# A change to a kernel

A Trainium2 kernel in Tile for eight cores. Each change is traced through the code before it is run; then its result is given, and at the end why.

## The inputs

From the reference program:

~~~python
kernel_name = 'mk_recurrent_d1_jaxref_r4_6bab86'
~~~

The reference program's inputs, by name, type and shape, before any split over the cores:

~~~text
L0_attn_x: bfloat16 [2, 2048, 256]
L0_attn_in_proj_w: bfloat16 [1024, 256]
L0_attn_conv_w: bfloat16 [512, 4]
L0_attn_conv_b: bfloat16 [512]
L0_attn_x_proj_w: bfloat16 [48, 512]
L0_attn_dt_proj_w: bfloat16 [512, 16]
L0_attn_dt_proj_b: bfloat16 [512]
L0_attn_A_log: bfloat16 [512, 16]
L0_attn_D: bfloat16 [512]
L0_attn_out_proj_w: bfloat16 [256, 512]
L0_attn_mlp_w1: bfloat16 [1024, 256]
L0_attn_mlp_w2: bfloat16 [256, 1024]
L0_ffn_gate_w: bfloat16 [256, 8]
L0_ffn_gate_b: bfloat16 [8]
L0_ffn_w1: bfloat16 [8, 256, 1024]
L0_ffn_b1: bfloat16 [8, 1024]
L0_ffn_w2: bfloat16 [8, 1024, 256]
L0_ffn_b2: bfloat16 [8, 256]
~~~

## The kernel

This version passes the check below.

~~~python
import numpy as np
import ml_dtypes
import concourse.bass as bass
from concourse import mybir
BF = mybir.dt.bfloat16
F32 = mybir.dt.float32
ACT = mybir.ActivationFunctionType
ALU = mybir.AluOpType
NJ = 4
TB = 64
TC = 512
EPS_LN = 1e-5
EPS_RMS = 1.1920929e-07
GROUPS = [list(range(8))]
def input_shard_spec():
    return {"L0_attn_A_log": (("core_b", "hbm"), None)}
def _constants():
    ident = np.eye(128)
    sel = np.zeros((128, 4, 32))
    mask = np.zeros((128, 4, 8))
    sele = np.zeros((128, 8, 128))
    for c in range(8):
        for s in range(16):
            for j in range(4):
                sel[c * 16 + s, j, c * 4 + j] = 1.0
    for d in range(128):
        m = d % 32
        mask[d, m % 4, m // 4] = -1.0
    for e in range(8):
        sele[e, e, :] = 1.0
    ones = np.ones((128, 128))
    parts = [ident, ones, sel.reshape(128, -1), mask.reshape(128, -1), sele.reshape(128, -1)]
    return np.concatenate(parts, axis=1).astype(ml_dtypes.bfloat16)
def kernel(tc, ins, outs):
    nc = tc.nc
    out = outs[0]
    g = lambda n: ins["L0_" + n]
    x_d = g("attn_x")
    pid = nc.sync.partition_id()
    V, S, G, T = nc.vector, nc.scalar, nc.gpsimd, nc.tensor
    cst_np = _constants()
    cst_d = nc.inline_tensor(cst_np, name="cst_tab")
    hm_np = np.ones((8, 24, 1), np.float32)
    hm_np[0, 0:6] = 0.0
    hm_d = nc.inline_tensor(hm_np, name="halo_tab")
    from contextlib import ExitStack
    es = ExitStack()
    with es:
        W = es.enter_context(tc.sbuf_pool(name="w", bufs=1))
        K = es.enter_context(tc.sbuf_pool(name="keep", bufs=1))
        H = es.enter_context(tc.sbuf_pool(name="head", bufs=2))
        M = es.enter_context(tc.sbuf_pool(name="scan", bufs=2))
        P = es.enter_context(tc.psum_pool(name="mm", bufs=3))
        PD = es.enter_context(tc.psum_pool(name="pd", bufs=2))
        PY = es.enter_context(tc.psum_pool(name="py", bufs=1))
        es.enter_context(tc.manual_schedule())
        def mmps(shape, dt=F32):
            return P.tile(shape, dt, name="mm", tag="mm")
        S.preload_act_table_set("natural_log_exp_and_others")
        xt = K.tile([128, NJ, 256], BF, name="xt")
        xv = x_d.rearrange("b (j u) c -> b u j c", j=NJ)
        for b in range(2):
            nc.sync.dma_start(out=xt[b * TB:(b + 1) * TB, 0:1, :], in_=xv[b, bass.ds(pid * TB, TB), 0:1, :])
        xh0 = K.tile([6, 256], BF, name="xh0")
        xhr = K.tile([18, 256], BF, name="xhr")
        off0 = (pid * TB + (TC - 3)) % TC
        for b in range(2):
            nc.sync.dma_start(out=xh0[b * 3:b * 3 + 3, :], in_=x_d[b, bass.ds(off0, 3), :])
        cst = W.tile([128, 416], BF, name="cst")
        sele_t = W.tile([128, 1024], BF, name="sele_t")
        nc.scalar.dma_start(out=cst[:], in_=cst_d[:, 0:416])
        ident = cst[:, 0:128]
        ones = cst[:, 128:256]
        sel = cst[:, 256:384].rearrange("p (j m) -> p j m", j=4)
        maskj = cst[:, 384:416]
        sele = sele_t[:].rearrange("p (e m) -> p e m", e=8)
        stage = W.tile([128, 7168], BF, name="stage", tag="stage")
        win_n = stage[:, 0:2048].rearrange("p (a b) -> p a b", a=8)
        winv = g("attn_in_proj_w").rearrange("(k p) c -> p k c", p=128)
        nc.scalar.dma_start(out=win_n[:, 0:4, :], in_=winv[:, 0:4, :])
        cw = W.tile([128, 4, 5], BF, name="cw")
        nc.gpsimd.dma_start(out=cw[:, :, 0:4], in_=g("attn_conv_w").rearrange("(k p) c -> p k c", p=128))
        nc.gpsimd.dma_start(out=cw[:, :, 4:5], in_=g("attn_conv_b").rearrange("(k p o) -> p k o", p=128, o=1))
        hmask = K.tile([6, 1], F32, name="hmask")
        nc.sync.dma_start(out=hmask[:], in_=hm_d[bass.ds(pid, 1), 0:6, :].rearrange("a p o -> (a p) o"))
        xpw_n = W.tile([48, 512], BF, name="xpw_n")
        nc.scalar.dma_start(out=xpw_n[:], in_=g("attn_x_proj_w")[:, :])
        dtw_n = W.tile([128, 4, 16], BF, name="dtw_n")
        nc.gpsimd.dma_start(out=dtw_n[:], in_=g("attn_dt_proj_w").rearrange("(k p) c -> p k c", p=128))
        dtw = W.tile([17, 512], BF, name="dtw")
        nc.gpsimd.dma_start(out=dtw[16:17, :], in_=g("attn_dt_proj_b").rearrange("(o d) -> o d", o=1))
        alog = W.tile([128, 16], BF, name="alog")
        nc.gpsimd.dma_start(out=alog[:], in_=g("attn_A_log")[:, :])
        nc.sync.dma_start(out=win_n[:, 4:8, :], in_=winv[:, 4:8, :])
        for b in range(2):
            nc.sync.dma_start(out=xt[b * TB:(b + 1) * TB, 1:NJ, :], in_=xv[b, bass.ds(pid * TB, TB), 1:NJ, :])
        for j in range(1, NJ):
            for b in range(2):
                r0 = ((j - 1) * 2 + b) * 3
                nc.sync.dma_start(out=xhr[r0:r0 + 3, :], in_=x_d[b, bass.ds(pid * TB + (j * TC - 3), 3), :])
        gww = W.tile([128, 2, 8], BF, name="gww")
        nc.gpsimd.dma_start(out=gww[:], in_=g("ffn_gate_w").rearrange("(k p) e -> p k e", p=128))
        gb = W.tile([128, 8], BF, name="gb")
        nc.gpsimd.dma_start(out=gb[:], in_=g("ffn_gate_b").rearrange("(o e) -> o e", o=1).to_broadcast([128, 8]))
        Dv = W.tile([128, 4], BF, name="Dv")
        nc.gpsimd.dma_start(out=Dv[:].unsqueeze(2), in_=g("attn_D").rearrange("(k p o) -> p k o", p=128, o=1))
        b1p = W.tile([128, 1024], BF, name="b1p")
        b2p = W.tile([128, 256], BF, name="b2p")
        V.memset(b1p[:], 0.0)
        V.memset(b2p[:], 0.0)
        nc.sync.dma_start(out=sele_t[:], in_=cst_d[:, 416:1440])
        nc.sync.dma_start(out=b1p[0:8, :], in_=g("ffn_b1")[:, :])
        nc.sync.dma_start(out=b2p[0:8, :], in_=g("ffn_b2")[:, :])
        w1, w2 = [None] * 8, [None] * 8
        def load_expert(e):
            w1[e] = W.tile([128, 2, 1024], BF, name="w1", bufs=3)
            w2[e] = W.tile([128, 8, 256], BF, name="w2", bufs=3)
            nc.sync.dma_start(out=w1[e][:], in_=g("ffn_w1")[e].rearrange("(k p) h -> p k h", p=128))
            nc.sync.dma_start(out=w2[e][:], in_=g("ffn_w2")[e].rearrange("(k p) d -> p k d", p=128))
        wo_n = stage[:, 2048:3072].rearrange("p (a b) -> p a b", a=2)
        m1_n = stage[:, 3072:5120].rearrange("p (a b) -> p a b", a=8)
        m2_n = stage[:, 5120:7168].rearrange("p (a b) -> p a b", a=2)
        def stats(src, n, mv, i):
            st = K.tile([n, 6], F32, name="st", bufs=2)
            V.bn_stats(st[0:n, :], src)
            V.bn_aggr(mv[0:n, i, :], st[0:n, :])
        def rstd(mv, rr):
            V.tensor_scalar(rr[:, :, 0], mv[:, :, 1], EPS_LN, None, ALU.add)
            V.tensor_scalar(rr[:, :, 1], mv[:, :, 1], 1.0 + EPS_RMS, EPS_RMS * EPS_LN, ALU.mult, ALU.add)
            f = rr[:].rearrange("p a b -> p (a b)")
            S.activation(f, f, ACT.Ln)
            S.activation(f, f, ACT.Exp, scale=-0.5)
        mv0 = K.tile([128, 2, 2], F32, name="mv0")
        rr0 = K.tile([128, 2, 2], F32, name="rr0")
        mvr = K.tile([128, 4, 2], F32, name="mvr")
        rrr = K.tile([128, 4, 2], F32, name="rrr")
        V.memset(mv0[:], 1.0)
        V.memset(mvr[:], 1.0)
        mean = [mv0[:, 0, 0:1]] + [mvr[:, i, 0:1] for i in range(3)]
        rs1 = [rr0[:, 0, 0:1]] + [rrr[:, i, 0:1] for i in range(3)]
        rs2 = [rr0[:, 0, 1:2]] + [rrr[:, i, 1:2] for i in range(3)]
        xr = K.tile([128, NJ, 2, 2, TB + 3], BF, name="xr")
        xn = K.tile([128, NJ, 256], BF, name="xn")
        lgr = K.tile([128, NJ, 8], F32, name="lgr")
        xnT = K.tile([128, 2, NJ, 128], BF, name="xnT")
        zs = K.tile([128, NJ, 4, 128], BF, name="zs")
        xdz = K.tile([128, NJ, 4, 128], BF, name="xdz")
        R = [None] * NJ
        winT = W.tile([128, 2, 1024], BF, name="winT")
        diag = W.tile([128, 20, 128], BF, name="diag")
        def win_half(h):
            ps = mmps([128, 2, 512], BF)
            for k in range(2):
                for m in range(4):
                    T.transpose(ps[:, k, m * 128:(m + 1) * 128], win_n[:, 4 * h + m, k * 128:(k + 1) * 128], ident)
            S.copy(winT[:, 0, h * 512:(h + 1) * 512], ps[:, 0, :])
            (V.tensor_copy if h == 0 else S.copy)(winT[:, 1, h * 512:(h + 1) * 512], ps[:, 1, :])
        def diag_part(eng, m):
            eng.tensor_tensor(
                diag[:, 5 * m:5 * m + 5, :], ident.unsqueeze(1).to_broadcast([128, 5, 128]),
                cw[:, m, :].unsqueeze(2).to_broadcast([128, 5, 128]), ALU.mult)
        stats(xt[:, 0, :], 128, mv0, 0)
        stats(xh0[:], 6, mv0, 1)
        rstd(mv0, rr0)
        V.tensor_mul(rr0[0:6, 1, 1:2], rr0[0:6, 1, 1:2], hmask[:])
        xrn = H.tile([128, 256], BF, name="xrn")
        V.tensor_scalar(xrn[:], xt[:, 0, :], mean[0], rs2[0], ALU.subtract, ALU.mult)
        xhn = K.tile([18, 256], BF, name="xhn")
        V.tensor_scalar(xhn[0:6, :], xh0[:], mv0[0:6, 1, 0:1], rr0[0:6, 1, 1:2], ALU.subtract, ALU.mult)
        win_half(0)
        ps = mmps([128, 2, 128 + 8], BF)
        for k in range(2):
            T.transpose(ps[:, k, 0:128], xrn[:, k * 128:(k + 1) * 128], ident)
            T.transpose(ps[:, k, 128:134], xhn[0:6, k * 128:(k + 1) * 128], ident[0:6, 0:6])
        for k in range(2):
            S.copy(xr[:, 0, k, :, 0:3], ps[:, k, 128:134].rearrange("p (b u) -> p b u", b=2))
        V.tensor_copy(xr[:, 0, :, :, 3:], ps[:, :, 0:128].rearrange("p k (b u) -> p k b u", b=2))
        diag_part(G, 2)
        diag_part(G, 3)
        diag_part(V, 0)
        diag_part(V, 1)
        xpd = W.tile([128, 4, 16], BF, name="xpd")
        xpB = W.tile([128, 4, 128], BF, name="xpB")
        xpC = W.tile([128, 4, 128], BF, name="xpC")
        aex = W.tile([128, 16], F32, name="aex")
        WA = W.tile([128, 4, 128], BF, name="WA")
        selF = W.tile([128, 8], F32, name="selF")
        def prep1():
            ps = mmps([128, 4, 48], BF)
            for m in range(4):
                T.transpose(ps[:, m, :], xpw_n[:, m * 128:(m + 1) * 128], ident[0:48, 0:48])
            S.copy(xpd[:], ps[:, :, 0:16])
            for t, o in ((xpB, 16), (xpC, 32)):
                (S.copy if o == 16 else V.tensor_copy)(
                    t[:].rearrange("p m (c s) -> p m c s", c=8),
                    ps[:, :, o:o + 16].unsqueeze(2).to_broadcast([128, 4, 8, 16]))
            ps = mmps([16, 512], BF)
            for m in range(4):
                T.transpose(ps[:, m * 128:(m + 1) * 128], dtw_n[:, m, :], ident)
            S.copy(dtw[0:16, :], ps[:])
        def prep1b():
            S.activation(aex[:], alog[:], ACT.Exp)
            V.tensor_tensor(
                WA[:].rearrange("p j (c s) -> p (j c) s", c=8),
                aex[:].unsqueeze(1).to_broadcast([128, 32, 16]),
                maskj.unsqueeze(2).to_broadcast([128, 32, 16]), ALU.mult)
        def sigm(pool, hps, n, tag):
            e = pool.tile([128, n], F32, name="e_" + tag)
            S.activation(e[:], hps, ACT.Exp, scale=-1.0)
            S.activation(e[:], e[:], ACT.Ln, bias=1.0)
            S.activation(e[:], e[:], ACT.Exp, scale=-1.0)
            return e
        def silu(pool, o, hps, n, tag):
            e = sigm(pool, hps, n, tag)
            V.tensor_tensor(o, hps, e[:], ALU.mult)
        def exchange(dst, src, pat, rep, stream):
            with tc.collective(replica_groups=GROUPS, shared_outs=[dst], sems=1, stream=stream) as cc:
                (recv,) = cc.sems
                kw = {"repeat": pat} if rep else {"rearrange": pat}
                inc = cc.remote_dma_broadcast_einops(dst, src, remote_sem=recv, **kw)
                cc.wait_inc(recv, inc, acquire=[dst])
        def pre_stats():
            for i in range(3):
                stats(xt[:, i + 1, :], 128, mvr, i)
            stats(xhr[:], 18, mvr, 3)
            rstd(mvr, rrr)
            V.tensor_scalar(xhn[:], xhr[:], mvr[0:18, 3, 0:1], rrr[0:18, 3, 1:2], ALU.subtract, ALU.mult)
            ps = mmps([128, 2, 32], BF)
            for k in range(2):
                T.transpose(ps[:, k, 0:18], xhn[:, k * 128:(k + 1) * 128], ident[0:18, 0:18])
            for k in range(2):
                S.copy(xr[:, 1:NJ, k, :, 0:3], ps[:, k, 0:18].rearrange("p (j b u) -> p j b u", j=3, b=2))
        def pre(j):
            src = xt[:, j, :]
            V.tensor_scalar(xn[:, j, :], src, mean[j], rs1[j], ALU.subtract, ALU.mult)
            if j > 0:
                xrn = H.tile([128, 256], BF, name="xrn")
                V.tensor_scalar(xrn[:], src, mean[j], rs2[j], ALU.subtract, ALU.mult)
            ps = mmps([128, 6, 128], BF)
            for k in range(2):
                if j > 0:
                    T.transpose(ps[:, k, :], xrn[:, k * 128:(k + 1) * 128], ident)
                T.transpose(ps[:, 2 + k, :], xn[:, j, k * 128:(k + 1) * 128], ident)
                T.transpose(ps[:, 4 + k, :], src[:, k * 128:(k + 1) * 128], ident)
            if j > 0:
                V.tensor_copy(xr[:, j, :, :, 3:], ps[:, 0:2, :].rearrange("p k (b u) -> p k b u", b=2))
            S.copy(xnT[:, :, j, :], ps[:, 2:4, :])
            xT = H.tile([128, 2, 128], BF, name="xT")
            S.copy(xT[:], ps[:, 4:6, :])
            yield
            ps = mmps([128, 8])
            for k in range(2):
                T.matmul(ps[:], xT[:, k, :], gww[:, k, :], start=k == 0, stop=k == 1)
            V.tensor_copy(lgr[:, j, :], ps[:])
            yield
        sw = W.tile([128, 8], F32, name="sw")
        gwT = W.tile([128, NJ, 128], BF, name="gwT")
        def gating():
            G.memset(gwT[:], 0.0)
            G.tensor_copy(selF[:], sele[:, :, 0])
            ps = mmps([128, 8])
            for k in range(2):
                T.matmul(ps[:], ones, gww[:, k, :], start=k == 0, stop=k == 1)
            V.tensor_copy(sw[:], ps[:])
            lg = K.tile([128, NJ, 8], F32, name="lg")
            m8 = K.tile([128, NJ, 8], F32, name="m8")
            for j in range(NJ):
                V.tensor_scalar(lg[:, j, :], sw[:], mean[j], None, ALU.mult)
                V.tensor_tensor(lg[:, j, :], lgr[:, j, :], lg[:, j, :], ALU.subtract)
                V.scalar_tensor_tensor(lg[:, j, :], lg[:, j, :], rs1[j], gb[:], ALU.mult, ALU.add)
                V.max(m8[:, j, :], lg[:, j, :])
            yield
            ex = K.tile([128, NJ, 8], F32, name="ex")
            sm = K.tile([128, NJ], F32, name="sm")
            V.tensor_tensor(ex[:], lg[:], m8[:, :, 0:1].to_broadcast([128, NJ, 8]), ALU.subtract)
            S.activation(ex[:].rearrange("p a b -> p (a b)"), ex[:].rearrange("p a b -> p (a b)"), ACT.Exp)
            yield
            V.tensor_reduce(sm[:], ex[:], mybir.AxisListType.X, ALU.add)
            V.reciprocal(sm[:], sm[:])
            gw = K.tile([128, NJ, 8], BF, name="gw")
            for j in range(NJ):
                V.scalar_tensor_tensor(ex[:, j, :], lg[:, j, :], m8[:, j, 1:2], ex[:, j, :], ALU.is_ge, ALU.mult)
                V.tensor_scalar(gw[:, j, :], ex[:, j, :], sm[:, j:j + 1], None, ALU.mult)
            yield
            ps = mmps([8, NJ, 128], BF)
            for j in range(NJ):
                T.transpose(ps[:, j, :], gw[:, j, :], ident)
            S.copy(gwT[0:8, :, :], ps[:])
            yield
        def head(j):
            first = j == 0
            xp = H.tile([128, 4, 2, TB + 3], BF, name="xp")
            for h in range(2):
                ps = mmps([128, 2, 2 * (TB + 3)])
                for mm in range(2):
                    m = 2 * h + mm
                    for k in range(2):
                        T.matmul(ps[:, mm, :], winT[:, k, m * 128:(m + 1) * 128],
                                 xr[:, j, k, :, :].rearrange("p b u -> p (b u)"), start=k == 0, stop=k == 1)
                (V.tensor_copy if first and h else S.copy)(
                    xp[:, 2 * h:2 * h + 2, :, :].rearrange("p m b u -> p m (b u)"), ps[:])
                if not first:
                    yield
            ps = mmps([128, 4, 128])
            for m in range(4):
                for k in range(4):
                    T.matmul(ps[:, m, :].rearrange("p (b u) -> p b u", b=2), diag[:, m * 5 + k, :], xp[:, m, :, k:k + TB], start=k == 0, stop=False)
                T.matmul(ps[:, m, :], diag[:, m * 5 + 4, :], ones, start=False, stop=True)
                if m == 1:
                    yield
            xc = H.tile([128, 4, 128], BF, name="xc")
            cps = ps[:].rearrange("p m t -> p (m t)")
            e = sigm(H, cps, 512, "h")
            if first:
                prep1()
            yield
            V.tensor_tensor(xc[:].rearrange("p m t -> p (m t)"), cps, e[:], ALU.mult)
            yield
            ps = mmps([128, 3, 128])
            for i, (wt, mo) in enumerate(((xpd, 16), (xpB, 128), (xpC, 128))):
                for m in range(4):
                    T.matmul(ps[0:mo, i, :], wt[:, m, :], xc[:, m, :], start=m == 0, stop=m == 3)
            dtl = H.tile([17, 128], BF, name="dtl")
            G.memset(dtl[:], 1.0)
            (V.tensor_copy if first else S.copy)(dtl[0:16, :], ps[0:16, 0, :])
            snd = H.tile([128, 2, 4, 4, TB], BF, name="snd", bufs=1)
            yield
            ps2 = mmps([128, 4, 128])
            for m in range(4):
                T.matmul(ps2[:, m, :], dtw[:, m * 128:(m + 1) * 128], dtl[:], start=True, stop=True)
            if first:
                prep1b()
            for b in range(2):
                S.copy(snd[:, b, :, 2:4, :],
                       ps[:, 1:3, b * TB:(b + 1) * TB].unsqueeze(1).to_broadcast([128, 4, 2, TB]))
            yield
            psf = ps2[:].rearrange("p m t -> p (m t)")
            av = H.tile([128, 512], F32, name="av", tag="e_h")
            S.activation(av[:], psf, ACT.Exp)
            (V if first else G).tensor_scalar(av[:], av[:], 1e15, None, ALU.min)
            yield
            S.activation(av[:], av[:], ACT.Ln, bias=1.0)
            yield
            V.tensor_tensor(snd[:, :, :, 0, :], ps2[:].rearrange("p q (b u) -> p b q u", b=2),
                            av[:].rearrange("p (q b u) -> p b q u", q=4, b=2), ALU.max)
            V.tensor_tensor(snd[:, :, :, 1, :], snd[:, :, :, 0, :], xc[:].rearrange("p q (b u) -> p b q u", b=2), ALU.mult)
            yield
            R[j] = M.tile([128, 8, 4, TB], BF, name="R", bufs=3)
            exchange(R[j][:].rearrange("p r k u -> p r (k u)"), snd[:].rearrange("p b q k u -> p (b q) (k u)"),
                     "R p S f -> S p R f", False, "a")
            yield
            ps = mmps([128, 4, 128])
            for m in range(4):
                for k in range(2):
                    T.matmul(ps[:, m, :].rearrange("p (b u) -> p b u", b=2), winT[:, k, 512 + m * 128:512 + (m + 1) * 128],
                             xr[:, j, k, :, 3:], start=k == 0, stop=k == 1)
            e = sigm(H, ps[:].rearrange("p m t -> p (m t)"), 512, "h")
            yield
            V.tensor_tensor(zs[:, j, :, :].rearrange("p m t -> p (m t)"), ps[:].rearrange("p m t -> p (m t)"), e[:], ALU.mult)
            t = H.tile([128, 4, 128], BF, name="xd", tag="xd")
            G.tensor_tensor(t[:], xc[:], Dv[:].unsqueeze(2).to_broadcast([128, 4, 128]), ALU.mult)
            yield
            G.tensor_tensor(xdz[:, j, :, :], t[:], zs[:, j, :, :], ALU.mult)
            yield
        hprev = [None] * 4
        Y = [K.tile([128, 8, TB], BF, name=f"Y{j}") for j in range(NJ)]
        NQ = 4 * NJ
        du = [None] * NJ
        DR, AT, HT = {}, {}, {}
        yps = {}
        def load_du(j):
            du[j] = M.tile([128, 512], BF, name="du")
            V.tensor_copy(du[j][:].rearrange("p (r u) -> p r u", r=8), R[j][:, :, 1, :])
        def load_dr(n):
            if n >= NQ:
                return
            j, jj = divmod(n, 4)
            if jj == 0:
                load_du(j)
            DR[n] = M.tile([128, 4, 512], BF, name="DR", bufs=5)
            for i in range(4):
                r0 = 32 * i + jj
                nc.sync.dma_start(out=DR[n][:, i, :],
                                  in_=du[j][r0:r0 + 29:4, :].unsqueeze(1).to_broadcast([8, 16, 512]))
        def bmul(n, eng):
            if n >= NQ:
                return
            j = n // 4
            v = DR[n][:].rearrange("p i (r u) -> p i r u", r=8)
            eng.tensor_tensor(v, v, R[j][:, :, 2, :].unsqueeze(1).to_broadcast([128, 4, 8, TB]), ALU.mult)
        PDT = {}
        def pdmm(n, i):
            if n >= NQ:
                return
            j, jj = divmod(n, 4)
            pd = PD.tile([128, 512], F32, name="pd")
            T.matmul(pd[:].rearrange("p (r u) -> p r u", r=8), WA[32 * i:32 * i + 32, jj, :],
                     R[j][32 * i:32 * i + 32, :, 0, :], start=True, stop=True)
            PDT[n, i] = pd
        def expo(n, i):
            if n >= NQ:
                return
            at = M.tile([128, 512], F32, name="at", bufs=8)
            S.activation(at[:], PDT.pop((n, i))[:], ACT.Exp)
            AT[n, i] = at
        def scan1(n, i):
            j, jj = divmod(n, 4)
            if i == 0:
                HT[n] = M.tile([128, 4, 512], BF, name="ht", bufs=3)
            init = 0.0 if j == 0 else hprev[jj][:, i:i + 1]
            V.tensor_tensor_scan(HT[n][:, i, :], AT.pop((n, i))[:], DR[n][:, i, :], init, ALU.mult, ALU.add)
        def vmul(n, eng):
            j, jj = divmod(n, 4)
            ht = HT[n]
            if j < NJ - 1:
                cy = M.tile([128, 4], F32, name=f"cy{jj}")
                V.tensor_copy(cy[:], ht[:, :, 511])
                hprev[jj] = cy
            v = ht[:].rearrange("p i (r u) -> p i r u", r=8)
            eng.tensor_tensor(v, v, R[j][:, :, 3, :].unsqueeze(1).to_broadcast([128, 4, 8, TB]), ALU.mult)
        def red(n):
            j, jj = divmod(n, 4)
            if jj == 0:
                yps[j] = PY.tile([128, 512], F32, name="yp")
            for i in range(4):
                T.matmul(yps[j][32 * i:32 * i + 32, :], sel[:, jj, :], HT[n][:, i, :], start=jj == 0, stop=jj == 3)
            if jj == 3:
                ys = M.tile([128, 8, TB], BF, name="ys")
                S.copy(ys[:].rearrange("p r u -> p (r u)"), yps[j][:])
                exchange(Y[j][:], ys[:], "R p S f -> S p R f", False, "b")
        woT = W.tile([128, 4, 256], BF, name="woT")
        m1T = W.tile([128, 2, 1024], BF, name="m1T")
        m2T = W.tile([128, 8, 256], BF, name="m2T")
        def load2():
            nc.sync.dma_start(out=wo_n, in_=g("attn_out_proj_w").rearrange("(k p) c -> p k c", p=128))
            nc.sync.dma_start(out=m1_n, in_=g("attn_mlp_w1").rearrange("(k p) c -> p k c", p=128))
            nc.sync.dma_start(out=m2_n, in_=g("attn_mlp_w2").rearrange("(k p) c -> p k c", p=128))
        def prep2():
            ps = mmps([128, 4, 256], BF)
            for m in range(4):
                for k in range(2):
                    T.transpose(ps[:, m, k * 128:(k + 1) * 128], wo_n[:, k, m * 128:(m + 1) * 128], ident)
            S.copy(woT[:], ps[:])
            yield
            for k in range(2):
                ps = mmps([128, 1024], BF)
                for m in range(8):
                    T.transpose(ps[:, m * 128:(m + 1) * 128], m1_n[:, m, k * 128:(k + 1) * 128], ident)
                S.copy(m1T[:, k, :], ps[:])
                yield
            for h in range(2):
                ps = mmps([128, 4, 256], BF)
                for mm in range(4):
                    m = h * 4 + mm
                    for k in range(2):
                        T.transpose(ps[:, mm, k * 128:(k + 1) * 128], m2_n[:, k, m * 128:(m + 1) * 128], ident)
                S.copy(m2T[:, h * 4:(h + 1) * 4, :], ps[:])
                yield
        gs = K.tile([128, NJ, 256], BF, name="gs")
        XG, GW = {}, {}
        def expert_prep(e):
            ps = mmps([128, 512])
            T.matmul(ps[:], sele[:, e, :], gwT[:].rearrange("p a t -> p (a t)"), start=True, stop=True)
            gr = H.tile([128, 512], BF, name="gr")
            S.copy(gr[:], ps[:])
            XG[e] = H.tile([128, 2, 512], BF, name="xg")
            G.tensor_tensor(XG[e][:], xnT[:].rearrange("p k a t -> p k (a t)"),
                            gr[:].unsqueeze(1).to_broadcast([128, 2, 512]), ALU.mult)
            GW[e] = H.tile([128, 512], BF, name="gwe")
            V.tensor_scalar(GW[e][:], gwT[:].rearrange("p a t -> p (a t)"), selF[:, e:e + 1], None, ALU.mult)
        def moe():
            acc = PY.tile([128, NJ, 256], F32, name="acc")
            expert_prep(0)
            yield
            for tt in range(NJ):
                T.matmul(acc[:, tt, :], gwT[:, tt, :], b2p[:], start=tt % 2 == 0, stop=False, skip_group_check=True)
            pend = []
            def second():
                hd, e, hb = pend.pop(0)
                for tt in range(NJ):
                    T.matmul(acc[:, tt, :], hd[:, tt * 128:(tt + 1) * 128], w2[e][:, hb, :],
                             start=False, stop=(e == 7 and hb == 7), skip_group_check=True)
                if hb == 7 and e + 3 < 8:
                    load_expert(e + 3)
            for e in range(8):
                for hb in range(8):
                    ps = mmps([128, 512])
                    T.matmul(ps[:], b1p[:, hb * 128:(hb + 1) * 128], GW[e][:], start=True, stop=False)
                    for k in range(2):
                        T.matmul(ps[:], w1[e][:, k, hb * 128:(hb + 1) * 128], XG[e][:, k, :], start=False, stop=k == 1)
                    hd = H.tile([128, 512], BF, name="hd", bufs=4)
                    S.activation(hd[:], ps[:], ACT.Relu)
                    pend.append((hd, e, hb))
                    if len(pend) > 2:
                        second()
                    if hb == 2 and e < 7:
                        expert_prep(e + 1)
                    yield
            while pend:
                second()
            yield
            for hh in range(2):
                silu(H, gs[:, 2 * hh:2 * hh + 2, :].rearrange("p a t -> p (a t)"),
                     acc[:, 2 * hh:2 * hh + 2, :].rearrange("p a t -> p (a t)"), 512, "h")
                yield
        x1s = [K.tile([128, 256], F32, name=f"x1_{j}") for j in range(NJ)]
        def tail(j):
            last = j == NJ - 1
            E1 = V if last else G
            yg = H.tile([128, 4, 2, TB], BF, name="yg")
            E1.tensor_tensor(yg[:], Y[j][:].rearrange("p (b q) u -> p q b u", b=2),
                             zs[:, j, :, :].rearrange("p q (b u) -> p q b u", b=2), ALU.mult)
            E1.tensor_tensor(yg[:].rearrange("p q b u -> p q (b u)"), yg[:].rearrange("p q b u -> p q (b u)"), xdz[:, j, :, :], ALU.add)
            yield
            ps = mmps([128, 256])
            for m in range(4):
                T.matmul(ps[:], yg[:, m, :, :].rearrange("p b u -> p (b u)"), woT[:, m, :], start=m == 0, stop=m == 3)
            x1 = x1s[j]
            V.tensor_tensor(x1[:], ps[:], xn[:, j, :], ALU.add)
            yield
            sq = H.tile([128, 256], F32, name="sq", bufs=1)
            ss = H.tile([128, 1], F32, name="ss")
            S.activation(sq[:], x1[:], ACT.Square, accum_out=ss[:])
            V.tensor_scalar(ss[:], ss[:], 1.0 / 256, EPS_RMS, ALU.mult, ALU.add)
            yield
            S.activation(ss[:], ss[:], ACT.Ln)
            S.activation(ss[:], ss[:], ACT.Exp, scale=-0.5)
            x1n = H.tile([128, 256], BF, name="x1n")
            yield
            V.tensor_scalar(x1n[:], x1[:], ss[:], None, ALU.mult)
            ps = mmps([128, 2, 128], BF)
            for k in range(2):
                T.transpose(ps[:, k, :], x1n[:, k * 128:(k + 1) * 128], ident)
            x1T = H.tile([128, 2, 128], BF, name="x1T")
            yield
            (V.tensor_copy if last else S.copy)(x1T[:], ps[:])
            hm = H.tile([128, 8, 128], BF, name="hm")
            pend = []
            for h in range(2):
                ps = mmps([128, 4, 128])
                for i in range(4):
                    m = h * 4 + i
                    for k in range(2):
                        T.matmul(ps[:, i, :], m1T[:, k, m * 128:(m + 1) * 128], x1T[:, k, :], start=k == 0, stop=k == 1)
                pf = ps[:].rearrange("p m t -> p (m t)")
                e = sigm(H, pf, 512, "h")
                yield
                V.tensor_tensor(hm[:, h * 4:(h + 1) * 4, :].rearrange("p m t -> p (m t)"), pf, e[:], ALU.mult)
                yield
            ps = mmps([128, 256])
            for m in range(8):
                T.matmul(ps[:], hm[:, m, :], m2T[:, m, :], start=m == 0, stop=m == 7)
            yield
            V.tensor_tensor(x1[:], x1[:], ps[:], ALU.add)
            yield
        def final(j0, n):
            ob = H.tile([128, n, 256], BF, name=f"ob{n}", bufs=1)
            for i in range(n):
                j = j0 + i
                x1 = x1s[j]
                E = V if n == 1 else G
                E.tensor_tensor(x1[:], x1[:], gs[:, j, :], ALU.mult)
                E.tensor_tensor(ob[:, i, :], x1[:], xt[:, j, :], ALU.add)
            og = W.tile([128, 8, n, 256], BF, name=f"og{n}", tag="stage" if n > 1 else "og1")
            exchange(og[:].rearrange("p r n c -> p r (n c)"), ob[:].rearrange("p n c -> p (n c)"), "R p f -> S p R f", True, "c")
            for i in range(n):
                j = j0 + i
                for b in range(2):
                    nc.sync.dma_start(
                        out=out[b, j * TC:(j + 1) * TC, :].rearrange("(r u) c -> u r c", r=8),
                        in_=og[b * TB:(b + 1) * TB, :, i, :])
        def run(gen):
            for _ in gen:
                pass
        hgen = head(0)
        hsteps = [0]
        for k_ in hgen:
            hsteps[0] += 1
            if R[0] is not None:
                break
        load_expert(0)
        win_half(1)
        pre_stats()
        for j in range(NJ):
            run(pre(j))
        load2()
        run(hgen)
        load_expert(1)
        run(gating())
        h1 = head(1)
        mg = moe()
        for _ in range(5):
            next(h1)
        load_dr(0)
        load_dr(1)
        for _ in range(4):
            next(h1)
        bmul(0, V)
        bmul(1, G)
        pdmm(0, 0)
        pdmm(0, 1)
        expo(0, 0)
        expo(0, 1)
        pdmm(0, 2)
        pdmm(0, 3)
        expo(0, 2)
        expo(0, 3)
        next(mg)
        load_dr(2)
        load_expert(2)
        def chain_all():
            yield from h1
            yield from head(2)
            yield from head(3)
            yield from prep2()
            for j in range(NJ - 1):
                while slot[0] < 16 * (j + 1) + 8:
                    yield
                yield from tail(j)
        slot = [0]
        ch = chain_all()
        moe_done = [0.0]
        MOE_UNITS = 64
        RATE = 1.08
        def step_chain():
            next(ch, None)
        for n in range(NQ):
            bmul(n + 2, G)
            for i in range(4):
                if i == 2:
                    load_dr(n + 3)
                if i % 2 == 0:
                    pdmm(n + 1, i)
                    pdmm(n + 1, i + 1)
                scan1(n, i)
                expo(n + 1, i)
                moe_done[0] += RATE
                while moe_done[0] >= 1:
                    moe_done[0] -= 1
                    next(mg, None)
                step_chain()
                if i == 1 and n > 0:
                    red(n - 1)
                slot[0] += 1
            vmul(n, V)
        slot[0] = 1000
        run(mg)
        red(NQ - 1)
        run(ch)
        final(0, 3)
        run(tail(3))
        final(3, 1)
~~~

## The check

Each version is built for the chip and then run in the instruction-level simulator with its race detector on. The run must end, and the outputs must be finite and agree with the reference within bounds. A version can fail by a data race, a semaphore race, a deadlock, NaN or inf, wrong values, a read of memory that it has not written, or a refusal by the build. The simulator fills memory that was never written with NaN and refuses most reads of bytes that still belong to an earlier tile. Tile gives a tile its slot at its first write; tiles of one tag take their slots in the order in which the code first writes them, while other ready work may be reordered; a deadlock over slots is found when the kernel is built. The race detector takes semaphore waits and drains, with what follows from them, as order. Queue order serves between TensorE's matmuls and transposes, except in the row-tile case below; on another engine it does not order a compute instruction's write after an earlier compute instruction's read, whatever the distance. It also counts as data races, when nothing orders them, two engines on one PSUM bank and 32-partition quadrant, reads included; two matmuls from different row tiles of one tiling mode into one bank and quadrant; and two Pool instructions in which different Q7 cores both read or both write the same 16 partitions, the cores being counted from each operand's start partition. A wait on an engine's compute instruction covers its earlier compute instructions. Most reads of SBUF or PSUM bytes last written under another tensor's name are refused, padding included.

## Change 1, to the kernel above

~~~diff
--- before.py
+++ after.py
@@ -18,7 +18,7 @@
     ident = np.eye(128)
     sel = np.zeros((128, 4, 32))
     mask = np.zeros((128, 4, 8))
-    sele = np.zeros((128, 8, 128))
+    imask = np.zeros((128, 4))
     for c in range(8):
         for s in range(16):
             for j in range(4):
@@ -26,17 +26,15 @@
     for d in range(128):
         m = d % 32
         mask[d, m % 4, m // 4] = -1.0
-    for e in range(8):
-        sele[e, e, :] = 1.0
+        imask[d, d // 32] = 1.0
     ones = np.ones((128, 128))
-    parts = [ident, ones, sel.reshape(128, -1), mask.reshape(128, -1), sele.reshape(128, -1)]
+    parts = [ident, ones, sel.reshape(128, -1), mask.reshape(128, -1), imask]
     return np.concatenate(parts, axis=1).astype(ml_dtypes.bfloat16)
 def kernel(tc, ins, outs):
     nc = tc.nc
     out = outs[0]
     g = lambda n: ins["L0_" + n]
     x_d = g("attn_x")
-    pid = nc.sync.partition_id()
     V, S, G, T = nc.vector, nc.scalar, nc.gpsimd, nc.tensor
     cst_np = _constants()
     cst_d = nc.inline_tensor(cst_np, name="cst_tab")
@@ -51,7 +49,7 @@
         H = es.enter_context(tc.sbuf_pool(name="head", bufs=2))
         M = es.enter_context(tc.sbuf_pool(name="scan", bufs=2))
         P = es.enter_context(tc.psum_pool(name="mm", bufs=3))
-        PD = es.enter_context(tc.psum_pool(name="pd", bufs=2))
+        AE = es.enter_context(tc.psum_pool(name="pe", bufs=2))
         PY = es.enter_context(tc.psum_pool(name="py", bufs=1))
         es.enter_context(tc.manual_schedule())
         def mmps(shape, dt=F32):
@@ -59,6 +57,10 @@
         S.preload_act_table_set("natural_log_exp_and_others")
         xt = K.tile([128, NJ, 256], BF, name="xt")
         xv = x_d.rearrange("b (j u) c -> b u j c", j=NJ)
+        cw = W.tile([128, 4, 5], BF, name="cw")
+        nc.sync.dma_start(out=cw[:, :, 0:4], in_=g("attn_conv_w").rearrange("(k p) c -> p k c", p=128))
+        nc.sync.dma_start(out=cw[:, :, 4:5], in_=g("attn_conv_b").rearrange("(k p o) -> p k o", p=128, o=1))
+        pid = nc.sync.partition_id()
         for b in range(2):
             nc.sync.dma_start(out=xt[b * TB:(b + 1) * TB, 0:1, :], in_=xv[b, bass.ds(pid * TB, TB), 0:1, :])
         xh0 = K.tile([6, 256], BF, name="xh0")
@@ -66,21 +68,17 @@
         off0 = (pid * TB + (TC - 3)) % TC
         for b in range(2):
             nc.sync.dma_start(out=xh0[b * 3:b * 3 + 3, :], in_=x_d[b, bass.ds(off0, 3), :])
-        cst = W.tile([128, 416], BF, name="cst")
-        sele_t = W.tile([128, 1024], BF, name="sele_t")
-        nc.scalar.dma_start(out=cst[:], in_=cst_d[:, 0:416])
+        cst = W.tile([128, 420], BF, name="cst")
+        nc.scalar.dma_start(out=cst[:], in_=cst_d[:, :])
         ident = cst[:, 0:128]
         ones = cst[:, 128:256]
         sel = cst[:, 256:384].rearrange("p (j m) -> p j m", j=4)
         maskj = cst[:, 384:416]
-        sele = sele_t[:].rearrange("p (e m) -> p e m", e=8)
+        imask = cst[:, 416:420]
         stage = W.tile([128, 7168], BF, name="stage", tag="stage")
         win_n = stage[:, 0:2048].rearrange("p (a b) -> p a b", a=8)
         winv = g("attn_in_proj_w").rearrange("(k p) c -> p k c", p=128)
         nc.scalar.dma_start(out=win_n[:, 0:4, :], in_=winv[:, 0:4, :])
-        cw = W.tile([128, 4, 5], BF, name="cw")
-        nc.gpsimd.dma_start(out=cw[:, :, 0:4], in_=g("attn_conv_w").rearrange("(k p) c -> p k c", p=128))
-        nc.gpsimd.dma_start(out=cw[:, :, 4:5], in_=g("attn_conv_b").rearrange("(k p o) -> p k o", p=128, o=1))
         hmask = K.tile([6, 1], F32, name="hmask")
         nc.sync.dma_start(out=hmask[:], in_=hm_d[bass.ds(pid, 1), 0:6, :].rearrange("a p o -> (a p) o"))
         xpw_n = W.tile([48, 512], BF, name="xpw_n")
@@ -104,12 +102,10 @@
         nc.gpsimd.dma_start(out=gb[:], in_=g("ffn_gate_b").rearrange("(o e) -> o e", o=1).to_broadcast([128, 8]))
         Dv = W.tile([128, 4], BF, name="Dv")
         nc.gpsimd.dma_start(out=Dv[:].unsqueeze(2), in_=g("attn_D").rearrange("(k p o) -> p k o", p=128, o=1))
-        b1p = W.tile([128, 1024], BF, name="b1p")
+        b1n = W.tile([64, 128], BF, name="b1n")
         b2p = W.tile([128, 256], BF, name="b2p")
-        V.memset(b1p[:], 0.0)
         V.memset(b2p[:], 0.0)
-        nc.sync.dma_start(out=sele_t[:], in_=cst_d[:, 416:1440])
-        nc.sync.dma_start(out=b1p[0:8, :], in_=g("ffn_b1")[:, :])
+        nc.sync.dma_start(out=b1n[:], in_=g("ffn_b1").rearrange("e (h p) -> (e h) p", p=128))
         nc.sync.dma_start(out=b2p[0:8, :], in_=g("ffn_b2")[:, :])
         w1, w2 = [None] * 8, [None] * 8
         def load_expert(e):
@@ -159,6 +155,10 @@
             eng.tensor_tensor(
                 diag[:, 5 * m:5 * m + 5, :], ident.unsqueeze(1).to_broadcast([128, 5, 128]),
                 cw[:, m, :].unsqueeze(2).to_broadcast([128, 5, 128]), ALU.mult)
+        diag_part(G, 2)
+        diag_part(G, 3)
+        diag_part(V, 0)
+        diag_part(V, 1)
         stats(xt[:, 0, :], 128, mv0, 0)
         stats(xh0[:], 6, mv0, 1)
         rstd(mv0, rr0)
@@ -175,16 +175,12 @@
         for k in range(2):
             S.copy(xr[:, 0, k, :, 0:3], ps[:, k, 128:134].rearrange("p (b u) -> p b u", b=2))
         V.tensor_copy(xr[:, 0, :, :, 3:], ps[:, :, 0:128].rearrange("p k (b u) -> p k b u", b=2))
-        diag_part(G, 2)
-        diag_part(G, 3)
-        diag_part(V, 0)
-        diag_part(V, 1)
         xpd = W.tile([128, 4, 16], BF, name="xpd")
         xpB = W.tile([128, 4, 128], BF, name="xpB")
         xpC = W.tile([128, 4, 128], BF, name="xpC")
         aex = W.tile([128, 16], F32, name="aex")
-        WA = W.tile([128, 4, 128], BF, name="WA")
-        selF = W.tile([128, 8], F32, name="selF")
+        acol = W.tile([128, 4, 4], F32, name="acol")
+        b1c = W.tile([128, 64], F32, name="b1c")
         def prep1():
             ps = mmps([128, 4, 48], BF)
             for m in range(4):
@@ -200,10 +196,17 @@
             S.copy(dtw[0:16, :], ps[:])
         def prep1b():
             S.activation(aex[:], alog[:], ACT.Exp)
+            WA = H.tile([128, 4, 128], F32, name="WA", tag="e_h")
             V.tensor_tensor(
                 WA[:].rearrange("p j (c s) -> p (j c) s", c=8),
                 aex[:].unsqueeze(1).to_broadcast([128, 32, 16]),
                 maskj.unsqueeze(2).to_broadcast([128, 32, 16]), ALU.mult)
+            im = W.tile([128, 4], F32, name="im")
+            V.tensor_copy(im[:], imask)
+            ps = mmps([128, 4, 4])
+            for jj in range(4):
+                T.matmul(ps[:, jj, :], WA[:, jj, :], im[:], start=True, stop=True)
+            V.tensor_copy(acol[:], ps[:])
         def sigm(pool, hps, n, tag):
             e = pool.tile([128, n], F32, name="e_" + tag)
             S.activation(e[:], hps, ACT.Exp, scale=-1.0)
@@ -255,9 +258,12 @@
             yield
         sw = W.tile([128, 8], F32, name="sw")
         gwT = W.tile([128, NJ, 128], BF, name="gwT")
+        gw = K.tile([128, NJ, 8], BF, name="gw")
         def gating():
             G.memset(gwT[:], 0.0)
-            G.tensor_copy(selF[:], sele[:, :, 0])
+            ps = mmps([128, 64], BF)
+            T.transpose(ps[:], b1n[:], ident[0:64, 0:64])
+            S.copy(b1c[:], ps[:])
             ps = mmps([128, 8])
             for k in range(2):
                 T.matmul(ps[:], ones, gww[:, k, :], start=k == 0, stop=k == 1)
@@ -277,7 +283,6 @@
             yield
             V.tensor_reduce(sm[:], ex[:], mybir.AxisListType.X, ALU.add)
             V.reciprocal(sm[:], sm[:])
-            gw = K.tile([128, NJ, 8], BF, name="gw")
             for j in range(NJ):
                 V.scalar_tensor_tensor(ex[:, j, :], lg[:, j, :], m8[:, j, 1:2], ex[:, j, :], ALU.is_ge, ALU.mult)
                 V.tensor_scalar(gw[:, j, :], ex[:, j, :], sm[:, j:j + 1], None, ALU.mult)
@@ -369,46 +374,38 @@
         DR, AT, HT = {}, {}, {}
         yps = {}
         def load_du(j):
-            du[j] = M.tile([128, 512], BF, name="du")
-            V.tensor_copy(du[j][:].rearrange("p (r u) -> p r u", r=8), R[j][:, :, 1, :])
+            du[j] = M.tile([128, 2, 512], BF, name="du")
+            V.tensor_copy(du[j][:].rearrange("p k (r u) -> p k r u", r=8),
+                          R[j][:, :, 0:2, :].rearrange("p r k u -> p k r u"))
         def load_dr(n):
             if n >= NQ:
                 return
             j, jj = divmod(n, 4)
             if jj == 0:
                 load_du(j)
-            DR[n] = M.tile([128, 4, 512], BF, name="DR", bufs=5)
+            DR[n] = M.tile([128, 4, 2, 512], BF, name="DR", bufs=4)
             for i in range(4):
                 r0 = 32 * i + jj
-                nc.sync.dma_start(out=DR[n][:, i, :],
-                                  in_=du[j][r0:r0 + 29:4, :].unsqueeze(1).to_broadcast([8, 16, 512]))
+                nc.sync.dma_start(out=DR[n][:, i, :, :],
+                                  in_=du[j][r0:r0 + 29:4, :, :].unsqueeze(1).to_broadcast([8, 16, 2, 512]))
         def bmul(n, eng):
             if n >= NQ:
                 return
             j = n // 4
-            v = DR[n][:].rearrange("p i (r u) -> p i r u", r=8)
+            v = DR[n][:, :, 1, :].rearrange("p i (r u) -> p i r u", r=8)
             eng.tensor_tensor(v, v, R[j][:, :, 2, :].unsqueeze(1).to_broadcast([128, 4, 8, TB]), ALU.mult)
-        PDT = {}
-        def pdmm(n, i):
-            if n >= NQ:
-                return
-            j, jj = divmod(n, 4)
-            pd = PD.tile([128, 512], F32, name="pd")
-            T.matmul(pd[:].rearrange("p (r u) -> p r u", r=8), WA[32 * i:32 * i + 32, jj, :],
-                     R[j][32 * i:32 * i + 32, :, 0, :], start=True, stop=True)
-            PDT[n, i] = pd
         def expo(n, i):
             if n >= NQ:
                 return
-            at = M.tile([128, 512], F32, name="at", bufs=8)
-            S.activation(at[:], PDT.pop((n, i))[:], ACT.Exp)
+            at = M.tile([128, 512], F32, name="at", bufs=5)
+            S.activation(at[:], DR[n][:, i, 0, :], ACT.Exp, scale=acol[:, n % 4, i:i + 1])
             AT[n, i] = at
         def scan1(n, i):
             j, jj = divmod(n, 4)
             if i == 0:
                 HT[n] = M.tile([128, 4, 512], BF, name="ht", bufs=3)
             init = 0.0 if j == 0 else hprev[jj][:, i:i + 1]
-            V.tensor_tensor_scan(HT[n][:, i, :], AT.pop((n, i))[:], DR[n][:, i, :], init, ALU.mult, ALU.add)
+            V.tensor_tensor_scan(HT[n][:, i, :], AT.pop((n, i))[:], DR[n][:, i, 1, :], init, ALU.mult, ALU.add)
         def vmul(n, eng):
             j, jj = divmod(n, 4)
             ht = HT[n]
@@ -457,47 +454,50 @@
                 S.copy(m2T[:, h * 4:(h + 1) * 4, :], ps[:])
                 yield
         gs = K.tile([128, NJ, 256], BF, name="gs")
-        XG, GW = {}, {}
-        def expert_prep(e):
-            ps = mmps([128, 512])
-            T.matmul(ps[:], sele[:, e, :], gwT[:].rearrange("p a t -> p (a t)"), start=True, stop=True)
-            gr = H.tile([128, 512], BF, name="gr")
-            S.copy(gr[:], ps[:])
-            XG[e] = H.tile([128, 2, 512], BF, name="xg")
-            G.tensor_tensor(XG[e][:], xnT[:].rearrange("p k a t -> p k (a t)"),
-                            gr[:].unsqueeze(1).to_broadcast([128, 2, 512]), ALU.mult)
-            GW[e] = H.tile([128, 512], BF, name="gwe")
-            V.tensor_scalar(GW[e][:], gwT[:].rearrange("p a t -> p (a t)"), selF[:, e:e + 1], None, ALU.mult)
         def moe():
             acc = PY.tile([128, NJ, 256], F32, name="acc")
-            expert_prep(0)
-            yield
             for tt in range(NJ):
                 T.matmul(acc[:, tt, :], gwT[:, tt, :], b2p[:], start=tt % 2 == 0, stop=False, skip_group_check=True)
-            pend = []
+            pend, cur, mix = [], [None, None], []
             def second():
                 hd, e, hb = pend.pop(0)
+                if hb == 0:
+                    for p in range(2):
+                        cur[p] = AE.tile([128, 2, 256], F32, name="ae")
                 for tt in range(NJ):
-                    T.matmul(acc[:, tt, :], hd[:, tt * 128:(tt + 1) * 128], w2[e][:, hb, :],
-                             start=False, stop=(e == 7 and hb == 7), skip_group_check=True)
-                if hb == 7 and e + 3 < 8:
-                    load_expert(e + 3)
+                    T.matmul(cur[tt // 2][:, tt % 2, :], hd[:, tt * 128:(tt + 1) * 128], w2[e][:, hb, :],
+                             start=hb == 0 and tt % 2 == 0, stop=hb == 7, skip_group_check=True)
+                if hb == 7:
+                    dg = H.tile([128, NJ, 128], BF, name="dg")
+                    G.tensor_tensor(dg[:], ident.unsqueeze(1).to_broadcast([128, NJ, 128]),
+                                    gw[:, :, e:e + 1].to_broadcast([128, NJ, 128]), ALU.mult)
+                    oe = H.tile([128, NJ, 256], BF, name="oe")
+                    for p in range(2):
+                        S.copy(oe[:, 2 * p:2 * p + 2, :], cur[p][:])
+                    mix.append((dg, oe, e))
+                    if e + 3 < 8:
+                        load_expert(e + 3)
+            def mixin():
+                dg, oe, e = mix.pop(0)
+                for tt in range(NJ):
+                    T.matmul(acc[:, tt, :], dg[:, tt, :], oe[:, tt, :], start=False, stop=e == 7, skip_group_check=True)
             for e in range(8):
                 for hb in range(8):
                     ps = mmps([128, 512])
-                    T.matmul(ps[:], b1p[:, hb * 128:(hb + 1) * 128], GW[e][:], start=True, stop=False)
                     for k in range(2):
-                        T.matmul(ps[:], w1[e][:, k, hb * 128:(hb + 1) * 128], XG[e][:, k, :], start=False, stop=k == 1)
+                        T.matmul(ps[:], w1[e][:, k, hb * 128:(hb + 1) * 128],
+                                 xnT[:, k, :, :].rearrange("p a t -> p (a t)"), start=k == 0, stop=k == 1)
                     hd = H.tile([128, 512], BF, name="hd", bufs=4)
-                    S.activation(hd[:], ps[:], ACT.Relu)
+                    S.activation(hd[:], ps[:], ACT.Relu, bias=b1c[:, e * 8 + hb:e * 8 + hb + 1])
                     pend.append((hd, e, hb))
                     if len(pend) > 2:
                         second()
-                    if hb == 2 and e < 7:
-                        expert_prep(e + 1)
+                    if hb == 5 and mix:
+                        mixin()
                     yield
             while pend:
                 second()
+            mixin()
             yield
             for hh in range(2):
                 silu(H, gs[:, 2 * hh:2 * hh + 2, :].rearrange("p a t -> p (a t)"),
@@ -573,80 +573,70 @@
             for _ in gen:
                 pass
         hgen = head(0)
-        hsteps = [0]
-        for k_ in hgen:
-            hsteps[0] += 1
+        for _ in hgen:
             if R[0] is not None:
                 break
-        load_expert(0)
         win_half(1)
         pre_stats()
-        for j in range(NJ):
-            run(pre(j))
-        load2()
-        run(hgen)
-        load_expert(1)
-        run(gating())
+        run(pre(1))
         h1 = head(1)
-        mg = moe()
-        for _ in range(5):
-            next(h1)
+        next(h1)
         load_dr(0)
+        load_expert(0)
         load_dr(1)
-        for _ in range(4):
-            next(h1)
+        next(h1)
+        run(pre(2))
+        next(h1)
+        run(pre(3))
+        for i in range(4):
+            expo(0, i)
         bmul(0, V)
         bmul(1, G)
-        pdmm(0, 0)
-        pdmm(0, 1)
-        expo(0, 0)
-        expo(0, 1)
-        pdmm(0, 2)
-        pdmm(0, 3)
-        expo(0, 2)
-        expo(0, 3)
-        next(mg)
         load_dr(2)
+        load_expert(1)
+        load2()
         load_expert(2)
-        def chain_all():
+        def chain_a():
             yield from h1
             yield from head(2)
             yield from head(3)
-            yield from prep2()
             for j in range(NJ - 1):
                 while slot[0] < 16 * (j + 1) + 8:
                     yield
                 yield from tail(j)
-        slot = [0]
-        ch = chain_all()
-        moe_done = [0.0]
-        MOE_UNITS = 64
-        RATE = 1.08
-        def step_chain():
-            next(ch, None)
+        mg = moe()
+        def chain_b():
+            yield from gating()
+            moe_on[0] = True
+            yield from hgen
+            yield from prep2()
+        slot, moe_on, credit = [0], [False], [0.0]
+        ca, cb = chain_a(), chain_b()
+        RATE = 1.2
         for n in range(NQ):
             bmul(n + 2, G)
             for i in range(4):
                 if i == 2:
                     load_dr(n + 3)
-                if i % 2 == 0:
-                    pdmm(n + 1, i)
-                    pdmm(n + 1, i + 1)
                 scan1(n, i)
                 expo(n + 1, i)
-                moe_done[0] += RATE
-                while moe_done[0] >= 1:
-                    moe_done[0] -= 1
+                if moe_on[0]:
+                    credit[0] += RATE
+                while credit[0] >= 1:
+                    credit[0] -= 1
                     next(mg, None)
-                step_chain()
+                next(ca, None)
+                if slot[0] < 8:
+                    next(ca, None)
+                next(cb, None)
                 if i == 1 and n > 0:
                     red(n - 1)
                 slot[0] += 1
             vmul(n, V)
         slot[0] = 1000
+        red(NQ - 1)
         run(mg)
-        red(NQ - 1)
-        run(ch)
+        run(ca)
         final(0, 3)
         run(tail(3))
         final(3, 1)
~~~

### Trace

1. The diff, hunk by hunk.
- Constants: `sele` is dropped and `imask` [128,4] added; the table is 128+128+128+32+4 = 420 columns.
- `pid` is taken later; the `cw` loads move from the gpsimd queue to sync. Pool `PD` becomes `AE` (2 bufs).
- `cst` is 420 wide; `b1p` is replaced by `b1n` [64,128].
- `diag_part` is called before `stats`.
- `WA` becomes an F32 tile of tag `e_h`; `im`, `acol`, `b1c` are new.
- `gating`: `selF` goes, a transpose fills `b1c`, and `gw` is allocated outside.
- `du` and `DR` carry two planes; `DR` bufs 5 to 4; `at` bufs 8 to 5; `pdmm` goes; `expo` takes a per-partition scale.
- `moe`: per-expert sums in `ae`, a diagonal `dg`, a copy `oe`, and `mixin` into `acc`.
- The driver is rewritten with `chain_a` and `chain_b`; the calls of `pre` change.

2. Constants and early loads. Slices 0:128, 128:256, 256:384, 384:416, 416:420 match the table. `cw` is written under its own name before `diag_part` reads it, and `ident` comes from `cst`. `b1n` row is e*8+h, so the transpose gives column e*8+h, which is what `b1c[:, e * 8 + hb:...]` reads. These close.

3. `acol`. Is the product right? `T.matmul(ps[:, jj, :], WA[:, jj, :], im[:], ...)` sums over partition d the value -exp(alog[d,s]) where d%32 = 4c+jj, times 1 where d//32 = i. Output row c*16+s, column i holds -exp(alog[32i+4c+jj, s]). `DR[n][:, i]` takes rows `r0:r0+29:4` with r0 = 32i+jj, each repeated 16 times: the same channel. The largest slice is 99:128, in bounds. Both matmul operands are F32. Four complete groups with `start=True` use disjoint columns of one bank; per the Trainium skill's PSUM page a start clears bits and not data, so finished sums survive. `prep1b` runs in `head(0)` before `R[0]` is set, hence before `expo(0, 0)`. Closes.

4. `DR` and `at` slots. At n, i=2, `load_dr(n + 3)` adds to n, n+1, n+2: four live, four buffers; DR[n-1] was last read by `scan1(n-1, 3)`. `at`: after `scan1(n, i)` pops one, `expo(n+1, i)` writes one, so four are live plus one spare. `bmul(2, G)` at n=0 finds DR[2] from `load_dr(2)`. Closes.

5. PSUM. `mm` 3 banks, `ae` 2, `yp` 1, `acc` 2 banks (4 KiB): 8 in all. `ae`: start is at hb=0 with tt even, so tt odd finds clear bits and overwrites, and hb ≥ 1 adds. `acc`: tt 0 and 2 start their banks; `mixin` adds without a start. Closes.

6. Expert order. Unit u calls `second()` for u-2. (0,7) is unit 7, handled at unit 9 (e=1, hb=1), which appends to `mix`; `mixin` follows at hb=5. (7,7) is drained after the loop, then the last `mixin`. `load_expert(e + 3)` comes after the last reader of `w1[e]`, `w2[e]`. `dg` is the identity times `gw[:, tt, e]`, so the matmul scales token rows. Bias then Relu then the gate gives the same sum. Closes.

7. SBUF in bytes. W with `og1` about 70,008; K about 28,996; H about 38,504 (`oe` 4,096, `dg` 2,048, `e_h` 4,096, `snd` 4,096 among them); M is R 12,288 + du 4,096 + DR 32,768 + at 10,240 + ht 12,288 + cy 128 + ys 2,048 = 73,856. The sum is 211,364. The Trainium skill's SBUF page gives about 208 KiB usable, 212,992. About 1.6 KB remain, and rounding of the small tiles takes a few hundred bytes. It fits.

8. Interleaving of heads. `head(1)` yields 14 times; `R[1]` is set on the 11th `next`. Three come before the loop, then two per slot while slot < 8, so the 11th falls in slot 3. `load_dr(4)` is at n=1, i=2, slot 6: R[1] exists. R[2] is at the 25th `next`, slot 13, and is needed at slot 22. R[3] is at the 39th, slot 27, and is needed at slot 38; its buffer is R[0]'s, last read by `vmul(3, V)` after slot 15. Closes.

9. Does `head(2)` take the `xc` slot of `head(0)` (bufs 2) before the suspended `hgen` reads it? `head(2)` writes `xc` on its 5th `next`, the 19th overall, in slot 7. `chain_b` spends slots 0 to 3 on the four yields of `gating`; slot 4 resumes `hgen` (the z matmul), and slot 5 reads `xc` in `G.tensor_tensor(t[:], xc[:], ...)`. Slot 5 is before slot 7. The `e` written by `hgen` in slot 4 is read in slot 5, while `chain_a` in slot 5 writes no `e_h` tile. No slot cycle is found.

10. PSUM `mm` live across yields: before the loop only the convolution tile of `head(1)` (3rd `next`) is open during `run(pre(3))`; from slot 4 to 5 only the z tile of `hgen`, beside a short-lived MoE or head tile. Three slots suffice.

11. The calls of `pre`. Who writes plane 0 of `lgr`, `xn` and `xnT`? Before, `for j in range(NJ): run(pre(j))` ran j = 0, 1, 2, 3. Now the driver has `run(pre(1))`, `run(pre(2))`, `run(pre(3))`. The last hunk covers everything from `run` to the end, and no earlier hunk adds a call. `chain_a` holds `h1`, `head(2)`, `head(3)` and `tail(0)` to `tail(2)`; `chain_b` holds `gating`, `hgen` and `prep2`. None calls `pre(0)`.

12. Could another line write those bytes? The prologue for j = 0 writes `xr[:, 0, ...]`, through its own `xrn` and through `xhn`, and not `lgr`, `xn` or `xnT`; that serves `head(0)`. `lgr[:, j, :]` is written only by `V.tensor_copy(lgr[:, j, :], ps[:])` in `pre`; `xn[:, j, :]` and `xnT[:, :, j, :]` are also written only there. No memset touches the three, and they lie in `keep` with `bufs=1`, sharing with no tag. So plane 0 of each is never written.

13. First reader. At slot 0, `next(cb, None)` enters `gating`; its loop with j=0 runs `V.tensor_tensor(lg[:, j, :], lgr[:, j, :], lg[:, j, :], ALU.subtract)`, which reads `lgr[:, 0, :]`. Later `moe` reads `xnT[:, k, :, :]` over all four j, and `tail(0)` reads `xn[:, 0, :]`. All these reads are unconditional. The first meets the NaN fill in memory that no instruction wrote.

14. Weighing. Steps 2 to 10 find no build refusal, no slot deadlock and no wrong index. The missing `pre(0)` is certain on every schedule: the gating of block 0 reads `lgr[:, 0, :]` unwritten. NaN in the results would only follow from that read, so the forecast is a read of never-written memory, met in `gating` before the outputs are reached.

Verdict before the run: it reads memory that it has not written, or goes out of bounds (chance of passing: 2 in 100).

### Result

The version read memory that it had not written, or went out of bounds.

~~~text
concourse.bass_interp.WorkerFailure: Worker process crashed during simulation: 1 (exit code 1), 2 (exit code 1), 3 (exit code 1), 4 (exit code 1), 5 (exit code 1), 6 (exit code 1), 7 (exit code 1), 8 (exit code 1)
Worker 1 raised RuntimeError: Attempt to read data for sbuf tensor lgr_172 (id: 28) accessed memory that's uninitialized
(The other workers' errors are in this exception's `raised`, and on stderr.)
~~~

## Trying a fix

Steps 11 to 13 found it: without `pre(0)`, plane 0 of `lgr`, `xn` and `xnT` stays unwritten, and `lgr_172` in the message is the tensor `gating` reads first. Running `pre(0)` beside `pre(1)` supplies all three planes before any reader.

~~~diff
--- before.py
+++ after.py
@@ -579,4 +579,5 @@
         win_half(1)
         pre_stats()
+        run(pre(0))
         run(pre(1))
         h1 = head(1)
~~~

`pre(0)` needs `xt`, `mv0` and `rr0`, all written earlier, and takes no `xrn`. At that point `hgen` holds no open `mm` tile, so three buffers suffice, and `xT` has two. No SBUF is added, and the build already fitted. The main risk is a race or a value error later in the rewritten MoE or scan, which the first stop hid; steps 2 to 10 speak against one. Chance of passing: 88 in 100.

The patched version passed the check.

The run confirms that the absent `pre(0)` was the whole obstacle to passing; the patched version was not run on a chip. The patch cures the fault: plane 0 is computed, and the rest of the change stays. In "the tensor `gating` reads first", first holds only among the three named: `T.transpose(ps[:], b1n[:], ident[0:64, 0:64])` reads `b1n` before. By the code, the call could also stand later, before the driver loop, for instance ahead of `run(pre(2))`.

## Why change 1 failed

The rule that decides the case, that memory never written may as a rule not be read, comes from the check. Before the change, the loop `for j in range(NJ): run(pre(j))` protected these lines, since it filled every plane before `gating` ran. A chip would be harmed too: by the code itself, block 0's gate logits, expert inputs and residual would come from leftover bytes (not run).

The trace in hindsight. Steps 11 to 13 decided it, and they hold. Step 10 says "before the loop only the convolution tile of `head(1)` (3rd `next`) is open during `run(pre(3))`". The first `next(h1)` stops inside the xp loop after its copy, the second after the other copy, and the third at `if m == 1`, so that part holds. Its "from slot 4 to 5 only the z tile of `hgen`" holds too: `head(1)` opens and reads its own z tile within slot 4, before `hgen` opens its tile, and the tile that `head(2)` writes in slot 5 is copied out in the same step. The list of step 10 is not complete, though: `ps2` of `head(1)`, for one, stays open from slot 1 to slot 3. The patched version, with the same pools, settles that the slots and the space of steps 5, 7 and 10 suffice.

To carry over. When a loop over blocks is unrolled into separately placed calls, list the index of every call and match it with the planes that later code reads; a prologue that handles block 0 in part, as with `xr` here, does not stand in for the missing call.
